# A change to a kernel

A Trainium2 kernel in raw Bass. Each change is traced through the code before it is run; then its result is given, and at the end why.

## The inputs

The reference program's inputs, by name, type and shape:

~~~text
x: float32 [6250, 256]
src: int32 [100000]
dst: int32 [100000]
L0_gnn_W_in: float32 [256, 256]
L0_gnn_b_in: float32 [256]
L0_gnn_W_out: float32 [256, 256]
L0_gnn_b_out: float32 [256]
L0_gnn_W_ih: float32 [768, 512]
L0_gnn_b_ih: float32 [768]
L0_gnn_W_hh: float32 [768, 256]
L0_gnn_b_hh: float32 [768]
L0_ffn_router_w1: float32 [256, 128]
L0_ffn_router_b1: float32 [128]
L0_ffn_router_w2: float32 [128, 6]
L0_ffn_router_b2: float32 [6]
L0_ffn_expert_w1: float32 [6, 256, 256]
L0_ffn_expert_b1: float32 [6, 256]
L0_ffn_expert_w2: float32 [6, 256, 256]
L0_ffn_expert_b2: float32 [6, 256]
L0_ffn_expert_w3: float32 [6, 256, 256]
L0_ffn_expert_b3: float32 [6, 256]
~~~

## The kernel

This version passes the check below. Parts that the changes do not touch are left out, as marked.

~~~python
from contextlib import ExitStack
import concourse.bass as bass
from concourse import mybir
F32 = mybir.dt.float32
F32R = mybir.dt.float32r
F16 = mybir.dt.float16
I32 = mybir.dt.int32
U16 = mybir.dt.uint16
U32 = mybir.dt.uint32
ALU = mybir.AluOpType
ACT = mybir.ActivationFunctionType
AX_X = mybir.AxisListType.X
P = 128
NODES = 6250
EDGES = 100000
D = 256
NB = 50
NP = NB * P
NS = 784
HS = NS // 2
HALF = 64
RADIX = 64
LO_SCALE = 2048.0
BATCH = 4
RINGS = 4
RING = BATCH * RINGS
WIDE_RING = 32
OH = 8
# ... lines 29 to 35 stand in the diff
SETS = 4
SORT_BUFS = GROUP * SETS
COUNT_GROUPS = -(-NB // GROUP)
PLACE_GROUPS = NB // 2
GROUPS = COUNT_GROUPS + PLACE_GROUPS
SORT_GROUPS = SORTED_TILES // GROUP
COUNT_LOW = (4, 6, 8, 10, 12)
PLACE_LOW = (1, 3, 5, 7, 9)
STEPS = NS + 4
# ... lines 45 to 50 stand in the diff
LB = 5
GATE_STEPS = 4
NORM_STEPS = 2 + 3 + 3 * ROOT_STEPS
FFN_STEPS = 13
PLACE_STEPS = 10
LN_GROUPS = NB // LB
NE = 6
BIAS_ROWS = 36
G3 = 3 * D
CREDIT = 2
MORE = TILES - VISITS * VISIT_TILES
SPLIT_PAIRS = (0, 8, 16, MORE // 2, NB // 2)
SPLIT_WEIGHTS = (0, 1, 2, 2, 2)
ROW = D + 8
REGION_COLS = NP // P
LIST_PARTS = 3
LIST_COLS = LIST_PARTS * P
STREAMS = 4
ITERS = 54
BODIES = -(-ITERS // STREAMS)
LEAD = 96
assert TILES <= NS and NS % BATCH == 0 and (EDGES >> 7) // BATCH == BATCHES - 1
assert BODIES % 2 == 0 and (2 * NODES - NE) // (2 * P) + NE <= ITERS and NE * REGION_COLS + 1 <= LIST_COLS
assert 2 * ITERS + (NE - 1) * REGION_COLS - 2 * (NP // (2 * P)) + 1 <= LIST_COLS
assert MORE == NB - 3 and SORT_GROUPS % SETS == 0 and NB % 4 == 2
def gnn_moe_program(nc, x, edges, w, out, table, lists, means, routed):
    ctx = ExitStack()
    with ctx:
        def sb(name, shape, dt):
            return ctx.enter_context(nc.sbuf_tensor(name, shape, dt))
        def sem(name):
            return ctx.enter_context(nc.semaphore(name))
        pairs = [ctx.enter_context(nc.psum_tensor(f"bank{i}", [P, 2, 512], F32)) for i in range(4)]
        banks = [pairs[i // 2][:, i % 2, :] for i in range(8)]
        iota_cols = sb("iota_cols", [P, STEPS], F16)
        iota_bucket = sb("iota_bucket", [P, NB], F32)
        ones_col = sb("ones_col", [P, 1], F16)
        zeros16 = sb("zeros16", [P, 512], F16)
        ident = sb("ident", [P, P], F32)
        REGION = 38272
        region_at = -(-nc.sbuf_base // 32) * 32
        sb("region", [P, REGION], F32)
        LIVE = 27008
        at = {"sort": 0, "dense": 0, "live": LIVE, "over": 0}
        def carve(user, shape, dt=F32, twin=False):
            words = 1
            for n in shape:
                words *= n
            words = words // 2 if dt == F16 else words
            words = -(-words // 8) * 8
            offset = region_at + 4 * at[user]
            at[user] += words
            assert at[user] <= REGION, (user, at[user])
            views = [nc.alloc_sbuf_tensor_at(f"{user}_{at[user]}{mark}", [P, *shape], dt_, offset=offset)[:]
                     for mark, dt_ in (("", dt), ("_low", F32R))[0:2 if twin else 1]]
            return views if twin else views[0]
        def over(offset, shape, dt=F32):
            at["over"] += 1
            return nc.alloc_sbuf_tensor_at(f"over_{at['over']}", [P, *shape], dt, offset=offset)[:]
        def twin_sb(name, shape):
            offset = -(-nc.sbuf_base // 32) * 32
            whole = sb(name, shape, F32)
            return whole, nc.alloc_sbuf_tensor_at(name + "_low", shape, F32R, offset=offset)
        ones_wide = carve("sort", [HS])
        iota_down = carve("sort", [NB])
        pad_position = carve("sort", [1])
        lower = carve("sort", [P], F16)
        pick_row = carve("sort", [256], F16)
        lower_bucket = carve("sort", [P], F16)
        spread_row = carve("sort", [NB, P], F16)
        key = carve("sort", [2, NS], I32)
        scratch = [carve("sort", [NS], I32) for i in range(3)]
        valid = carve("sort", [NS], F32)
        bucket = carve("sort", [NS], F16)
        prefix = carve("sort", [NS], F32)
        base_digits = carve("sort", [NS], F16)
        bucket_base = sb("bucket_base", [P, 1], F32)
        base_digit = sb("base_digit", [P, 2], F32)
        base_row = carve("sort", [2 * HALF])
        count_digits = sb("count_digits", [P, 2], F16)
        bucket_i = sb("bucket_i", [P, 4], I32)
# ... lines 132 to 142 stand in the diff
        late = at["live"]
        step_gap = carve("live", [NS])
        first_slot = sb("first_slot", [P, 2], F32)
        first_place = sb("first_place", [P, 2], F32)
        first_batch = sb("first_batch", [1, 2, 64], I32)
        first_row = carve("sort", [64], I32)
        ones16 = sb("ones16", [NB, P], F16)
        bucket_key = sb("bucket_key", [P, NB + 1], F32)
        node_key = sb("node_key", [P, 2, P], F32)
# ... lines 152 to 158 stand in the diff
        ln_x = [carve("norm", [LB, D]) for _ in range(2)]
        assert at["norm"] <= LIVE - sort_words
        late_at = region_at + 4 * late
        ln_h = [over(late_at + 4 * k * LB * D, [LB, D]) for k in range(2)]
        ln_split = [over(late_at + 4 * (2 + k) * LB * D, [LB, 2 * D], F16) for k in range(2)]
        assert late + 4 * LB * D <= at["live"]
        gather_row = [gather_row_0, sb("gather_row_1", [P, NS], I32)]
        receiver = [receiver_0, sb("receiver_1", [P, NS], F32)]
        neg_mean, square_sum, rstd, rstd_plus, rstd_big, mean_scaled, mean_big, root_a, root_b = [
            sb(n, [P, NB + 1], F32) for n in ("neg_mean", "square_sum", "rstd", "rstd_plus", "rstd_big", "mean_scaled",
                                              "mean_big", "root_a", "root_b")]
        spread_base = sb("spread_base", [P, NB], F16)
        ring_at = -(-nc.sbuf_base // 32) * 32
        ring = sb("ring", [P, RING, 2 * D], F16)
        rings = (ring[:], over(region_at + 4 * LIVE, [WIDE_RING, 2 * D], F16))
        ring_slots = (RING, WIDE_RING)
        inv_count = sb("inv_count", [P, 4], F32)
        hi_mean = sb("hi_mean", [P, D], F32)
        mean_b = sb("mean_b", [P, D], F32)
        has_edge = sb("has_edge", [P, NB], F32)
        w_gate_at = -(-nc.sbuf_base // 32) * 32
        w_gate, gate_lo = twin_sb("w_gate", [P, 6, G3])
        gate_bias = sb("gate_bias", [4, G3 + D], F32)
        ring_words = ring[:].rearrange("p a b -> p (a b)").bitcast(F32)
        w_ih_raw = ring_words[:, 0:4 * G3].rearrange("p (a b) -> p a b", a=4)
        w_conv = ring_words[:, 4 * G3:4 * G3 + 4 * D].rearrange("p (a b) -> p a b", a=4)
        b_conv = sb("b_conv", [P, 8], F32)
        r_b1 = sb("r_b1", [P, 1], F32)
        r_w2 = sb("r_w2", [P, NE], F32)
        r_b2 = sb("r_b2", [P, 2, NE], F32)
        e_b1 = sb("e_b1", [P, NE, 2], F32)
        e_b2 = sb("e_b2", [P, NE, 2], F32)
        r_w1 = carve("dense", [2, P])
        e_b3 = carve("dense", [NE, D])
        e_w = [carve("dense", [NE, 2, D]) for _ in range(3)]
        gate_hi_at = region_at + 4 * at["dense"]
# ... lines 195 to 197 left out
        onehot_node = carve("dense", [OH, BATCH, P], F16)
        x_t_at = region_at + 4 * at["dense"]
# ... lines 200 to 203 left out
        assert at["dense"] <= LIVE - sort_words
        tile_hi, tile_lo = carve("dense", [6, P], F32R), carve("dense", [6, P], F32R)
        work_at = region_at + 4 * at["dense"]
        decode_rooms = (decode_work, [over(work_at + 4 * k * NS, [NS], I32) for k in range(3)])
        step_gaps = (step_gap, over(work_at + 12 * NS, [NS]))
        work_end = at["dense"] + 4 * NS
# ... lines 210 to 217 left out
        row_hot = carve("dense", [4, 2, P], F16)
        col_hot = carve("dense", [4, LIST_COLS], F16)
        assert work_end <= at["dense"]
        coefs = carve("dense", [2, ROW - D])
        live_rows = carve("dense", [2 * NE])
        ones_square = carve("dense", [P], F16)
        rank_lower = carve("dense", [P], F16)
        chosen = carve("dense", [2 * NE], F16)
# ... lines 226 to 229 left out
        assert at["dense"] <= LIVE
        rows = over(gate_hi_at, [2, STREAMS, 2, ROW])
        feat_T, hidden_T = [over(ring_at + 4 * k * STREAMS * 4 * P, [STREAMS, 2, 2 * P]) for k in range(2)]
        w_stage = over(w_gate_at, [STREAMS, 2, 2, D])
        result = over(x_t_at, [STREAMS, 2, D])
        trash = carve("dense", [ITERS, 2])
        part_lane = carve("dense", [LIST_PARTS, 2])
        list_T = carve("dense", [LIST_PARTS, 2 * P], F16)
        list_pick = carve("dense", [LIST_PARTS, ITERS, 2], F16)
# ... lines 239 to 279 left out
        ring_landed = [[sem(f"ring_landed{d}_{i}") for i in range(ring_slots[d] // BATCH)] for d in range(2)]
        store_landed = [sem(f"store_landed{i}") for i in range(2)]
        rows_in = [[sem(f"rows_in{i}_{k}") for k in range(STREAMS)] for i in range(2)]
        N_CONSTS = 21
        sums, counts = (banks[4], banks[6]), (banks[5], banks[7])
        sort_hi, sort_lo = banks[0:2], banks[2:4]
# ... lines 286 to 291 left out
        def four(bank):
            return bank[:].rearrange("p (a b) -> p a b", a=4)
# ... lines 294 to 297 left out
        def _(pool):
            g = nc.gpsimd
            c = S["consts"]
            g.iota(iota_cols[:], [[1, STEPS]], base=0, channel_multiplier=0,
# ... lines 302 to 339 left out
            g.affine_select(out=spread_base[:], in_=spread_base[:], compare_op=ALU.not_equal, fill=float(RADIX),
# ... lines 341 to 346 left out
            for t_ in range(SORTED_TILES, NS):
                g.indirect_dma_start(
                    out=lists[0][:], out_offset=bass.IndirectOffsetOnAxis(ap=list_at[:, t_:t_ + 1], axis=0),
                    in_=payload[:, 0, t_:t_ + 1], in_offset=None,
# ... lines 351 to 375 left out
            for d in range(2):
                pool.wait_ge(S["decoded"], 2 * d + 1)
                for i in range(TILES):
# ... lines 379 to 384 left out
                    g.indirect_dma_start(
                        out=rings[d][:, i % ring_slots[d], :], out_offset=None, in_=table[:],
                        in_offset=bass.IndirectOffsetOnAxis(ap=gather_row[d][:, i:i + 1], axis=0),
# ... lines 388 to 421 left out
        def _(sp):
# ... lines 423 to 455 left out
            sp.wait_ge(scatter_landed, (NS - SORTED_TILES) * 16)
# ... lines 457 to 477 left out
        def _(act):
# ... lines 479 to 547 left out
            def slot_steps(d, t, out_):
                a.activation(out_, iota_half, ACT.Sign, scale=-1.0, bias=slot_of[d][:, bass.ds(t, 1)]
# ... lines 550 to 552 left out
            with act.Fori(0, SORT_GROUPS // SETS) as r:
                for g_ in range(SETS):
                    act.wait_ge(S["sort_used"], r * SETS + (g_ + 1))
                    act.sem_inc(S["turn"], 1)
                    for k in ACT_TILES:
                        slot_steps(0, r * SORT_BUFS + (g_ * GROUP + k), slot_step[:, g_ * GROUP + k, :])
# ... lines 559 to 564 left out
            def visit_step(j, b, past):
# ... lines 566 to 568 left out
                slot_steps(1, at_ * VISIT_TILES + (past + 1),
                           slot_step[:, bass.ds(at_ * GROUP % SORT_BUFS + 1, 1), :].rearrange("p a m -> p (a m)"))
# ... lines 571 to 747 left out
        @block.vector
        def _(v):
            e = nc.vector
            steps = [0]
            def step(ins):
                steps[0] += 1
                ins.then_inc(S["dve_step"], 1)
                v.wait_ge(S["dve_step"], steps[0])
            v.sem_inc(S["merged"], 4)
            v.wait_ge(S["edges_in"], 16)
            def inverse_root(chain, y, variance, v_, t_, parts=1):
                chain(e.tensor_scalar(v_, variance, 1.0 / parts, EPS, ALU.mult, ALU.add))
                chain(e.tensor_single_scalar(t_.bitcast(I32), v_.bitcast(I32), 1, ALU.arith_shift_right))
                chain(e.tensor_scalar(y.bitcast(I32), t_.bitcast(I32), -1.0, float(ROOT_SEED), ALU.mult, ALU.add))
                for _ in range(ROOT_STEPS):
                    chain(e.tensor_tensor(t_, y, y, ALU.mult))
                    chain(e.scalar_tensor_tensor(out=t_, in0=t_, scalar=-0.5, in1=v_, op0=ALU.mult, op1=ALU.mult))
                    chain(e.scalar_tensor_tensor(out=y, in0=t_, scalar=1.5, in1=y, op0=ALU.add, op1=ALU.mult))
            def row_scales():
                v.wait_ge(S["ln_stats"], LN_GROUPS)
                inverse_root(step, rstd[:], square_sum[:], root_a[:], root_b[:], D)
                e.tensor_scalar(rstd_plus[:], rstd[:], 1.0, None, ALU.add)
                e.tensor_scalar(rstd_big[:], rstd[:], LO_SCALE, None, ALU.mult)
                step(e.tensor_tensor(mean_scaled[:], neg_mean[:], rstd[:], ALU.mult))
                e.tensor_scalar(mean_big[:], mean_scaled[:], LO_SCALE, None, ALU.mult).then_inc(S["rows_scaled"], 1)
            def low_rows(s_):
                k = s_ % 2
                v.wait_ge(S["hi_ready"], s_ + 1)
                e.tensor_tensor(ln_split[k][:, :, D:2 * D], ln_h[k], ln_split[k][:, :, 0:D], ALU.subtract
                                ).then_inc(S["split_ready"], 1)
            def positions(d):
                u0 = d * GROUPS
                k_, v_ = key[:, d, :], key[:, 1 - d, :]
                s0, s1, s2 = scratch
                step(e.tensor_single_scalar(s0, k_, 7, ALU.arith_shift_right))
                e.tensor_copy(bucket, s0)
# ... lines 784 to 795 stand in the diff
                step(e.tensor_scalar(position, iota_cols[:, 0:NS], float(P), pad_position[:, 0:1], ALU.mult, ALU.add))
                def onehot(b, k, number=iota_bucket):
                    e.tensor_scalar(slot_step[:, onehot_at + k, 0:NS], bucket, number[:, b], None, ALU.is_equal
                                    ).then_inc(S["onehot_ready"], 1)
                for g_ in range(COUNT_GROUPS):
                    v.wait_ge(S["onehot_used"], u0 + g_ + 1)
                    for b in range(g_ * GROUP, min(g_ * GROUP + GROUP, NB)):
                        onehot(slice(b, b + 1), b % (2 * GROUP), iota_down)
                    if d == 1 and g_ in COUNT_LOW:
                        low_rows(COUNT_LOW.index(g_))
                v.wait_ge(S["onehot_used"], u0 + COUNT_GROUPS + 2)
                for h in range(2):
                    cols = slice(h * HS, h * HS + HS)
                    step(e.tensor_tensor_scan(prefix[:, cols], ones_wide, banks[h][:, 0:HS],
                                              prefix[:, HS - 1:HS] if h else 0.0, ALU.mult, ALU.add))
                step(e.tensor_copy(bucket_i[:, 0:1], prefix[:, NS - 1:NS]))
                e.tensor_single_scalar(bucket_i[:, 1:2], bucket_i[:, 0:1], 7, ALU.arith_shift_right)
                step(e.tensor_single_scalar(bucket_i[:, 2:3], bucket_i[:, 0:1], P - 1, ALU.bitwise_and))
                e.tensor_copy(count_digits[:], bucket_i[:, 1:3]).then_inc(S["slots16_ready"], 1)
                v.wait_ge(S["slot_prefix_ready"], d + 1)
                step(e.tensor_copy(base_row[0:1, :], banks[7][0:1, 0:2 * HALF]))
                step(e.scalar_tensor_tensor(out=first_row[0:1, 0:NB], in0=base_row[0:1, 0:NB], scalar=float(P),
                                            in1=base_row[0:1, HALF:HALF + NB], op0=ALU.mult, op1=ALU.add))
                e.tensor_single_scalar(first_batch[0:1, d, 0:NB], first_row[0:1, 0:NB],
                                       7 + BATCH.bit_length() - 1, ALU.arith_shift_right)
                step(e.tensor_copy(base_digit[:], banks[6][:, 0:2]))
                step(e.scalar_tensor_tensor(out=bucket_base[:], in0=base_digit[:, 0:1], scalar=float(P),
                                            in1=base_digit[:, 1:2], op0=ALU.mult, op1=ALU.add))
                step(e.tensor_copy(bucket_i[:, 0:1], bucket_base[:]))
                e.tensor_single_scalar(bucket_i[:, 1:2], bucket_i[:, 0:1], 7, ALU.arith_shift_right)
                step(e.tensor_single_scalar(bucket_i[:, 2:3], bucket_i[:, 0:1], P - 1, ALU.bitwise_and))
                e.tensor_copy(first_slot[:, d:d + 1], bucket_i[:, 1:2])
                e.tensor_copy(first_place[:, d:d + 1], bucket_i[:, 2:3])
                for h in range(2):
                    cols = slice(h * HS, h * HS + HS)
                    step(e.scalar_tensor_tensor(out=s0[:, cols], in0=prefix[:, cols], scalar=bucket_base[:, 0:1],
                                                in1=banks[h][:, 0:HS], op0=ALU.add, op1=ALU.subtract))
                e.tensor_single_scalar(s1[0:HALF], s0[0:HALF], 6, ALU.arith_shift_right)
                step(e.tensor_single_scalar(s1[HALF:P], s0[HALF:P], RADIX - 1, ALU.bitwise_and))
                e.tensor_copy(base_digits, s1).then_inc(S["base_ready"], 1)
                def merge(k, pair, m):
                    e.copy_predicated(two(position), two(slot_step[:, onehot_at + k, 0:NS].bitcast(U16)),
                                      pairs[pair][:, :, 0:HS]).then_inc(S["merged"], 1)
                    v.wait_ge(S["merged"], m)
                for b in range(4):
                    onehot(slice(b, b + 1), b)
                for h_ in range(PLACE_GROUPS):
                    for b in (2 * h_ + 4, 2 * h_ + 5):
                        if b < NB:
                            onehot(slice(b, b + 1), b % 8)
                    v.wait_ge(S["onehot_used"], u0 + COUNT_GROUPS + 3 + h_)
                    for b in (2 * h_, 2 * h_ + 1):
                        merge(b % 8, b % 4, d * NB + b + 5)
                    if d == 1 and h_ in PLACE_LOW:
                        low_rows(len(COUNT_LOW) + PLACE_LOW.index(h_))
                step(e.tensor_copy(s0, position))
                e.tensor_single_scalar(s1, s0, 7, ALU.arith_shift_right)
                step(e.tensor_single_scalar(s2, s0, P - 1, ALU.bitwise_and))
                if d == 0:
                    e.scalar_tensor_tensor(out=list_at, in0=s2, scalar=float(2 * NS), in1=s1,
                                           op0=ALU.mult, op1=ALU.add).then_inc(S["list_at_ready"], 1)
                    v.wait_ge(S["list_at_ready"], 1)
                e.tensor_copy(slot_of[d], s1)
                step(e.tensor_copy(row_of[d], s2))
# ... lines 860 to 878 stand in the diff
                    v.wait_ge(S["node_onehot_used"], at_ + (OH + 1 - SETS))
                    v.sem_inc(S["turn"], 1)
                    if more is not None:
                        visit_sort(at_ * VISIT_TILES + more, VISIT_TILES, at_)
                    for i in range(VISIT_TILES):
                        visit_sort(at_ * VISIT_TILES + past + i, i, at_)
            def decode(d):
                s0, s1, s2 = decode_rooms[d]
                gap_ = step_gaps[d]
                if d == 0:
                    v.wait_ge(S["table_stored"], LN_GROUPS)
                e.tensor_scalar(onehot_bucket[0:NB, 0, :], iota_cols[0:NB, 0:NS], first_slot[0:NB, d:d + 1], None,
                                ALU.is_gt)
                e.tensor_scalar(onehot_bucket[0:NB, 1, :], iota_cols[0:NB, 0:NS], first_slot[0:NB, d:d + 1], None,
                                ALU.is_equal)
                step(e.tensor_scalar(row_mark[0:NB, :], iota_cols[0:NB, 0:P], first_place[0:NB, d:d + 1], None,
                                     ALU.is_ge))
                v.sem_inc(S["owners_marked"], 1)
                v.wait_ge(S["sort_summed"], d + 1)
                if d == 0:
                    v.wait_ge(S["list_in"], 16)
                def each(parts, make):
                    for h, a_, b_ in parts:
                        ins = make(h, a_, b_, slice(h * HS + a_, h * HS + b_))
                    step(ins)
                def difference(parts, out_, bank, scale):
                    each(parts, lambda h, a_, b_, cols: e.tensor_scalar(
                        gap_[:, cols], bank[h][:, a_ + 1:b_ + 1], scale, None, ALU.mult))
                    each(parts, lambda h, a_, b_, cols: e.scalar_tensor_tensor(
                        out=out_[:, cols], in0=bank[h][:, a_:b_], scalar=scale, in1=gap_[:, cols],
                        op0=ALU.mult, op1=ALU.subtract))
                for n_, parts in enumerate((((0, 0, LEAD),), ((0, LEAD, HS), (1, 0, HS)))):
                    cols = slice(n_ * LEAD, NS if n_ else LEAD)
                    difference(parts, s0, sort_lo, 0.5)
                    if d == 0:
# ... lines 914 to 920 stand in the diff
                for h in range(2):
                    cols = slice(h * HS, h * HS + HS)
                    step(e.scalar_tensor_tensor(out=receiver[d][:, cols], in0=owners[h][:, 0:HS],
                                                scalar=float(KEY), in1=s2[:, cols], op0=ALU.mult, op1=ALU.add))
                v.sem_inc(S["receivers_ready"], 1)
                v.wait_ge(S["decoded"], 2 * d + 2)
            with v.Fori(0, SORT_GROUPS // SETS) as r:
                for g_ in range(SETS):
                    v.wait_ge(S["sort_used"], r * SETS + (g_ + 1))
# ... lines 930 to 937 stand in the diff
                lo = v.value_load(first_batch[0:1, d, bass.ds(j, 1)], min_val=0, max_val=BATCHES - 1)
                hi = v.value_load(first_batch[0:1, d, bass.ds(j + 1, 1)], min_val=0, max_val=BATCHES - 1)
                e.tensor_scalar(node_key[:, k, :], iota_cols[:, 0:P], bucket_key[:, bass.ds(j, 1)], None, ALU.add
                                ).then_inc(S["key_ready"], 1)
                v.wait_ge(S["key_ready"], j + (d * NB + 1))
                v.sem_inc(S["turn"], 1)
                def visit(b):
                    at_ = b + j
                    v.wait_ge(S["node_onehot_used"], at_ + (d * VISITS + 1))
                    v.sem_inc(S["turn"], 1)
                    e.tensor_tensor(
                        onehot_node[:, bass.ds((at_ + d * VISITS) % OH, 1), :, :].rearrange("p a s m -> p (a s) m"),
                        receiver[d][:, bass.ds(b * BATCH, BATCH)].rearrange("p (s o) -> p s o", o=1
                                                                            ).to_broadcast([P, BATCH, P]),
                        node_key[:, k:k + 1, :].to_broadcast([P, BATCH, P]),
                        ALU.is_equal).then_inc(S["node_onehot_ready"], 1)
                    return at_
                at_ = visit(lo)
                visit_tiles(d, at_, past, j if more else None)
                return lo, hi, visit
            def more_onehots(d, begun, past=0):
                lo, hi, visit = begun
                v.sem_inc(S["turn"], 1)
                with v.If(hi > lo):
                    with v.Fori(lo + 1, hi + 1) as b:
                        at_ = visit(b)
                        visit_tiles(d, at_, past)
            def bucket_mean(d, j, k, dest):
                v.wait_ge(S["bucket_done"], j + (d * NB + 1))
                e.tensor_scalar(has_edge[:, bass.ds(j, 1)], counts[k][:, 0:1], 1.0, None, ALU.min)
                e.tensor_scalar(inv_count[:, 0:1], counts[k][:, 0:1], 1.0, LO_SCALE, ALU.max, ALU.mult
                                ).then_inc(S["inv_step"], 1)
                v.wait_ge(S["inv_step"], j + (d * NB + 1))
                e.reciprocal(inv_count[:, 1:2], inv_count[:, 0:1]).then_inc(S["inv_ready"], 1)
                v.wait_ge(S["inv_ready"], j + (d * NB + 1))
                v.wait_ge(S["hi_mean_ready"], j + (d * NB + 1))
# ... lines 974 to 990 left out
            def split_low(first, last):
                for i_ in range(first, last):
                    hi_, lo_, raw = weights[i_]
                    v.wait_ge(S["high_ready"], i_ + 1)
                    e.tensor_tensor(lo_, raw, hi_.bitcast(F32), ALU.subtract).then_inc(S["low_ready"], 1)
# ... lines 996 to 1013 left out
            def tile_a_low(r, o):
                v.wait_ge(S["tile_a_hi"], r * 2 + (o + 1))
                e.tensor_tensor(tile_lo[:, 0:4, :], four(rz_bank), tile_hi[:, 0:4, :].bitcast(F32),
                                ALU.subtract).then_inc(S["tile_a_ready"], 1)
# ... lines 1018 to 1032 left out
            def tile_b(r, o):
# ... lines 1034 to 1040 left out
                e.tensor_tensor(tile_lo[:, 4:6, :], turned_b, tile_hi[:, 4:6, :].bitcast(F32), ALU.subtract
                                ).then_inc(S["tile_b_ready"], 1)
            def new_rows(r, o, between=None):
# ... lines 1044 to 1057 left out
                next_(e.tensor_tensor(new_t, new_t, h_t[:, jj, :], ALU.subtract))
# ... lines 1059 to 1064 left out
                assert n["gate_step"] == GATE_STEPS
# ... lines 1066 to 1072 left out
            def normalise(q):
# ... lines 1074 to 1082 left out
                assert n["norm_step"] == NORM_STEPS
# ... lines 1084 to 1087 left out
                for jj in range(2):
                    ins = e.tensor_scalar(xn[:, jj, 0:D], x1[:, jj, :], ln_pair_mv[:, jj, 0:1],
                                          ln_pair_root[:, 0, jj:jj + 1], ALU.subtract, ALU.mult)
                ins.then_inc(S["xn_ready"], 1)
            def route(q, tail=False):
# ... lines 1093 to 1100 left out
                e.tensor_tensor(logits[:], logits[:], per_tile(rt[:, 0:2]).to_broadcast([P, 2, NE]), ALU.subtract
# ... lines 1102 to 1111 left out
                e.tensor_tensor(rt[:, 8:10], top[:, :, 1], top[:, :, 0], ALU.subtract
# ... lines 1113 to 1118 left out
                e.tensor_tensor(coef_two[:], iota_bucket[:, 0:NE].rearrange("p (a b e) -> p a b e", a=1, b=1
                                                                            ).to_broadcast([P, 2, 2, NE]),
                                rt[:, 16:20].rearrange("p (a b o) -> p a b o", a=2, o=1).to_broadcast([P, 2, 2, NE]),
                                ALU.is_equal)
# ... lines 1123 to 1138 left out
                assert n["ffn_step"] == FFN_STEPS, n
# ... lines 1140 to 1153 left out
            def places_split(l):
                def next_(ins):
                    link(ins, "place_step", l * PLACE_STEPS)
                next_(e.tensor_tensor(place_two[:, 1, :], place_sum[:], place_two[:, 0, :], ALU.subtract))
                next_(e.tensor_copy(place_i[:, 0, :], place_two[:].rearrange("p a b -> p (a b)")))
                next_(e.tensor_single_scalar(place_i[:, 1, :], place_i[:, 0, :], 7, ALU.arith_shift_right))
                next_(e.tensor_single_scalar(place_i[:, 2, :], place_i[:, 0, :], P - 1, ALU.bitwise_and))
                next_(e.tensor_copy(place_at[:], place_i[:, 1:3, :]))
                assert n["place_step"] == PLACE_STEPS
            def list_onehots(l):
                v.wait_ge(S["list_used"], l + 1)
                v.sem_inc(S["turn"], 1)
                for c in range(2):
                    for tt in range(2):
                        k = c * 2 + tt
                        for half, pay in ((0, iota_lag[:, bass.ds(l * 2 + tt, 1)]), (1, lane_plus[:, 0:1])):
                            e.tensor_scalar(row_hot[:, k, half, :], iota_cols[:, 0:P], place_at[:, 1, k:k + 1], pay,
                                            ALU.is_equal, ALU.mult)
                        ins = e.tensor_scalar(col_hot[:, k, :], iota_cols[:, 0:LIST_COLS], place_at[:, 0, k:k + 1],
                                              None, ALU.is_equal)
# ... lines 1174 to 1178 left out
            def next_key(j, k):
                e.tensor_scalar(node_key[:, k, :], iota_cols[:, 0:P], bucket_key[:, bass.ds(j, 1)], None, ALU.add
                                ).then_inc(S["key_ready"], 1)
            def node_onehots(j, k, lo, hi):
                v.wait_ge(S["key_ready"], j + (NB + 1))
                v.sem_inc(S["turn"], 1)
                def visit(b):
# ... lines 1186 to 1188 left out
                    e.tensor_tensor(
# ... lines 1190 to 1193 left out
                        ALU.is_equal).then_inc(S["node_onehot_ready"], 1)
# ... lines 1195 to 1249 left out
            def expert_tables():
# ... lines 1251 to 1258 left out
                step(e.tensor_single_scalar(tiles, zero_i, 8, ALU.arith_shift_right))
                step(e.tensor_copy(count, tiles))
                step(e.tensor_tensor_scan(ends, one, count, 0.0, ALU.mult, ALU.add))
                e.tensor_scalar(weight, count, -2.0, float(REGION_COLS), ALU.mult, ALU.add)
                e.tensor_scalar(start_, iota_cols[:, 0:ITERS], 2.0, 1.0, ALU.mult, ALU.add)
                step(e.tensor_tensor(past, iota_cols[:, 0:ITERS].rearrange("p (o i) -> p o i", o=1
# ... lines 1265 to 1272 left out
                for n_ in range(LIST_PARTS):
                    for h in range(2):
                        ins = e.tensor_scalar(list_pick[:, n_, :, h], column, part_lane[:, n_, h:h + 1], None,
                                              ALU.is_equal)
# ... lines 1277 to 1284 left out
            step(e.scalar_tensor_tensor(out=list_sum, in0=list_gap, scalar=float(P),
                                        in1=pick_bank[:, 2 * ITERS:4 * ITERS], op0=ALU.mult, op1=ALU.add))
            step(e.scalar_tensor_tensor(out=list_gap, in0=list_sum, scalar=0.0,
                                        in1=trash.rearrange("p a b -> p (a b)"), op0=ALU.is_equal, op1=ALU.mult))
# ... lines 1289 to 1330 left out
        def _(pe):
# ... lines 1332 to 1337 left out
            def fold_weights():
                pe.wait_ge(S["fold_in"], 11 * 16)
                bc = b_conv[:].rearrange("p (a c m) -> p a c m", a=2, c=2)
                for bank, lo_, hi_ in ((banks[0], 0, 2 * D), (banks[1], 2 * D, G3)):
                    for n_ in range(4):
                        ins = t.matmul(bank[0:2, 0:hi_ - lo_], bc[:, n_ // 2, n_ % 2, :], w_ih_raw[:, n_, lo_:hi_],
# ... lines 1344 to 1354 left out
            for d in range(2):
# ... lines 1356 to 1363 left out
                def count_buckets(buckets, buffers, ready):
                    for b, k in zip(buckets, buffers):
                        pe.wait_ge(S["onehot_ready"], ready + k)
                        for h in range(2):
                            ins = t.matmul(banks[h][:, 0:HS], pick_row[:, bass.ds(b + (P - NB), P)],
                                           slot_step[:, onehot_at + k, h * HS:h * HS + HS], start=False, stop=False,
                                           skip_group_check=True)
                    ins.then_inc(S["onehot_used"], 1)
                with pe.Fori(0, COUNT_GROUPS // 2) as r:
                    for g_ in range(2):
                        ks = range(g_ * GROUP, g_ * GROUP + GROUP)
                        count_buckets([r * (2 * GROUP) + k for k in ks], ks, r * (2 * GROUP) + (q0 + 1))
                done = COUNT_GROUPS // 2 * 2 * GROUP
                count_buckets(range(done, NB), range(NB - done), q0 + done + 1)
                if d == 1:
                    pe.wait_ge(S["fold_done"], 1)
                pe.wait_ge(S["slots16_ready"], d + 1)
                t.matmul(banks[6][:, 0:2], lower_bucket, count_digits[:], start=True, stop=True)
                for n_ in range(2):
                    ins = t.matmul(banks[7][0:1, n_ * HALF:n_ * HALF + HALF], count_digits[:, n_:n_ + 1],
                                   lower_bucket[:, 0:HALF], start=True, stop=True)
                ins.then_inc(S["slot_prefix_ready"], 1)
                pe.wait_ge(S["base_ready"], d + 1)
                if d == 0:
                    pe.wait_ge(S["spread_ready"], 4)
                def place_bucket(b, k, pair, ready):
                    pe.wait_ge(S["onehot_ready"], ready)
                    for h in range(2):
                        o = banks[2 * pair + h][:, 0:HS]
                        cols = slice(h * HS, h * HS + HS)
                        t.matmul(o, lower, slot_step[:, onehot_at + k, cols], start=True, stop=False)
                        ins = t.matmul(o, spread_row[:, b, :].rearrange("p a m -> p (a m)"),
                                       base_digits[:, cols], start=False, stop=True)
                    return ins
                with pe.Fori(0, NB // 8) as r:
                    for h_ in range(4):
                        pe.wait_ge(S["merged"], r * 8 + (d * NB + 2 * h_ + 2))
                        for i in (2 * h_, 2 * h_ + 1):
                            ins = place_bucket(bass.ds(r * 8 + i, 1), i, i % 4, r * 8 + (q0 + NB + i + 1))
                        ins.then_inc(S["onehot_used"], 1)
                for h_ in range(NB // 8 * 4, PLACE_GROUPS):
                    pe.wait_ge(S["merged"], d * NB + 2 * h_ + 2)
                    for b in (2 * h_, 2 * h_ + 1):
# ... lines 1407 to 1413 stand in the diff
                return ins
            def clear_sort():
                for bank in (*sort_hi, *sort_lo):
                    t.matmul(bank[:, 0:HS + 1], zeros16[:, 0:P], zeros16[:, 0:HS + 1], start=True, stop=False,
                             skip_group_check=True)
            pe.wait_ge(S["merged"], 2 * NB + 4)
            clear_sort()
            with pe.Fori(0, SORT_GROUPS // SETS) as r:
                for g_ in range(SETS):
                    for i in range(GROUP):
                        k = g_ * GROUP + i
                        pe.wait_ge(S["sort_ready"], r * SORT_BUFS + (k + 1))
# ... lines 1426 to 1432 stand in the diff
                pe.wait_ge(S["owners_marked"], d + 1)
                for h in range(2):
                    t.matmul(owners[h][:, 0:HS], ones16[:], onehot_bucket[0:NB, 0, h * HS:h * HS + HS],
                             start=True, stop=False)
                    ins = t.matmul(owners[h][:, 0:HS], row_mark[0:NB, :], onehot_bucket[0:NB, 1, h * HS:h * HS + HS],
                                   start=False, stop=True)
                ins.then_inc(S["owners_summed"], 1)
            def sort_tile(t, i, at_):
                pe.wait_ge(S["sort_ready"], t + (SORTED_TILES + 1))
# ... lines 1442 to 1449 stand in the diff
            pe.sem_inc(S["sort_summed"], 1)
            mark_owners(0)
            pe.wait_ge(S["decoded"], 2)
            clear_sort()
            pe.wait_ge(S["receivers_ready"], 1)
            def bucket_batches(d, j, count):
                pe.sem_inc(S["turn"], 1)
                return [pe.value_load(first_batch[0:1, d, bass.ds(j + i, 1)], min_val=0, max_val=BATCHES - 1)
                        for i in range(count)]
            def bucket_sum(d, j, k=0, more=False, ends=None):
                lo, hi = ends if ends is not None else bucket_batches(d, j, 2)
                pe.wait_ge(S["evac_done"], j + (d * (NB + 1) + 1))
                t.matmul(sums[k][:, :], zeros16[:, 0:P], zeros16[:], start=True, stop=False,
                         skip_group_check=True)
                t.matmul(counts[k][:, 0:1], zeros16[:, 0:P], ones_col[:], start=True, stop=False,
                         skip_group_check=True)
                def visit(b, frees):
                    at_ = b + j
                    pe.wait_ge(S["node_onehot_ready"], at_ + (d * VISITS + 1))
                    pe.wait_ge(S["rows_landed"], b + (d * BATCHES + 1))
                    pe.sem_inc(S["turn"], 1)
                    parts = ring_slots[d] // BATCH
                    buf, part = (at_ + d * VISITS) % OH, b % parts
                    batches = rings[d].rearrange("p (r s) m -> p r (s m)", r=parts)
                    hots = onehot_node[:].rearrange("p r s m -> p r (s m)")
                    for q in range(BATCH):
                        oh = hots[:, bass.ds(buf, 1), q * P:q * P + P].rearrange("p a m -> p (a m)")
                        rows = batches[:, bass.ds(part, 1), q * 2 * D:(q + 1) * 2 * D].rearrange("p a m -> p (a m)")
                        summed = t.matmul(sums[k][:, :], oh, rows, start=False, stop=False, skip_group_check=True)
                        ins = t.matmul(counts[k][:, 0:1], oh, ones_col[:], start=False, stop=False,
                                       skip_group_check=True)
                        if q == BATCH - 1 and frees:
                            summed.then_inc(S["slot_done"], BATCH)
                    if d == 0:
                        for i in range(VISIT_TILES):
                            ins = sort_tile(at_ * VISIT_TILES + (past + i), i, at_)
# ... lines 1486 to 1544 left out
            def n_products(r, o, part):
                if part == 0 and o > 0:
                    pe.wait_ge(S["pre_new_ready"], r * 2 + o)
                for n_ in (range(4), range(4, 6))[part]:
                    src_, wt = order[n_]
                    cols = slice(D, 2 * D) if wt >= 4 else slice(0, D)
                    product(n_bank[:, cols], (tile_hi[:, src_, :], tile_lo[:, src_, :]),
# ... lines 1552 to 1591 left out
            def clear_list():
                for bank, n_ in ((banks[6], 2), (banks[7], 1)):
                    t.matmul(bank[:, 0:n_ * 2 * P], zeros16[:, 0:P], zeros16[:, 0:n_ * 2 * P], start=True, stop=False,
# ... lines 1595 to 1641 left out
            for half in range(2):
                for n_ in range(LIST_PARTS):
                    ins = t.matmul(pick_bank[:, half * 2 * ITERS:(half + 1) * 2 * ITERS],
                                   list_T[:, n_, half * P:half * P + P],
# ... lines 1646 to 1703 left out
def kernel(**inputs):
# ... lines 1705 to 1715 left out
    g = {n.split("_", 1)[1]: _np.asarray(a) for n, a in inputs.items() if n.startswith("L0_")}
# ... lines 1717 to 1731 left out
    table = nc.dram_tensor("split_rows", (NP, 2 * D), F16, kind="Internal").ap()
# ... lines 1733 to 1738 left out
~~~

## The check

Each version is built for the chip and then run in the instruction-level simulator with its race detector on. The run must end, and the outputs must be finite and agree with the reference within bounds. A version can fail by a data race, a semaphore race, a deadlock, NaN or inf, wrong values, a read of memory that it has not written, or a refusal by the build. The simulator fills memory that was never written with NaN and refuses most reads of bytes that still belong to an earlier tile.

## Change 1, to the kernel above

~~~diff
--- before.py
+++ after.py
@@ -29,7 +29,7 @@
 BATCHES = NS // BATCH
 VISITS = BATCHES - 1 + NB
 KEY = 256
-SORTED_TILES = 448
+SORTED_TILES = 480
 TILES = -(-EDGES // P)
 VISIT_TILES = 3
 GROUP = 4
@@ -45,6 +45,7 @@
 ACT_TILES = (1, 3)
 LIST = 2 * NS * P
 SENTINEL = 8191
+OFFSET = 2048
 EPS = 1e-5
 ROOT_SEED = 0x5F3759DF
 ROOT_STEPS = 3
@@ -132,11 +133,13 @@
         carve("live", [GROUP * (STEPS // 2 + P)])
         sort_words = (SORT_BUFS - GROUP) * (STEPS // 2 + P)
         slot_step = over(region_at + 4 * (LIVE - sort_words), [SORT_BUFS, STEPS], F16)
-        row_payload = over(region_at + 4 * (LIVE - sort_words + SORT_BUFS * STEPS // 2), [SORT_BUFS, 2 * P], F16)
+        row_words_at = region_at + 4 * (LIVE - sort_words + SORT_BUFS * STEPS // 2)
+        row_word = over(row_words_at, [SORT_BUFS, P])
+        row_digit = over(row_words_at, [SORT_BUFS, 2 * P], F16).rearrange("p s (m h) -> p s h m", h=2)
         onehot_at = SORT_BUFS // 2
         iota_half = carve("live", [STEPS], F16)
         position = carve("sort", [NS], F32)
-        slot_of, row_of, pay_hi, pay_lo = [[carve(user, [NS]) for user in ("sort", "live")] for _ in range(4)]
+        slot_of, row_of, pay_word = [[carve(user, [NS]) for user in ("sort", "live")] for _ in range(3)]
         list_at = carve("sort", [NS], I32)
         payload = carve("sort", [2, NS], I32)
         raw_list = list_at
@@ -152,7 +155,7 @@
         gather_row_0 = carve("live", [NS], I32)
         receiver_0 = carve("live", [NS])
         decode_work = [carve("live", [NS], I32) for _ in range(3)]
-        assert 4 * (at["live"] - LIVE) - 2 * 4 * NS >= WIDE_RING * 4 * D
+        assert 4 * (at["live"] - LIVE) >= WIDE_RING * 4 * D
         onehot_bucket = carve("live", [2, NS], F16)
         row_mark = carve("live", [P], F16)
         at["norm"] = at["sort"]
@@ -784,12 +787,13 @@
                 e.tensor_scalar(valid, k_, float(SENTINEL), None, ALU.is_lt)
                 step(e.tensor_single_scalar(s1, k_, P - 1, ALU.bitwise_and))
                 step(e.scalar_tensor_tensor(out=s2, in0=v_, scalar=256.0, in1=s1, op0=ALU.mult, op1=ALU.add))
-                step(e.scalar_tensor_tensor(out=payload[:, d, :], in0=s2, scalar=1.0, in1=valid,
+                step(e.scalar_tensor_tensor(out=payload[:, d, :], in0=s2, scalar=OFFSET + 1.0, in1=valid,
                                             op0=ALU.add, op1=ALU.mult))
                 e.tensor_single_scalar(s0, payload[:, d, :], 11, ALU.arith_shift_right)
                 step(e.tensor_single_scalar(s1, payload[:, d, :], 2047, ALU.bitwise_and))
-                e.tensor_copy(pay_hi[d], s0)
-                step(e.tensor_copy(pay_lo[d], s1))
+                digits = pay_word[d].bitcast(F16).rearrange("p (n h) -> p n h", h=2)
+                e.tensor_copy(digits[:, :, 1], s0)
+                step(e.tensor_copy(digits[:, :, 0], s1))
                 if d == 0:
                     v.wait_ge(S["consts"], N_CONSTS)
                     e.tensor_scalar(iota_half, iota_cols[:], -0.5, None, ALU.add).then_inc(S["half_ready"], 1)
@@ -860,19 +864,16 @@
             positions(0)
             row_scales()
             positions(1)
-            def sort_step(d, t, i, rows_, slots):
-                for half, pay in ((0, pay_hi[d]), (1, pay_lo[d])):
-                    ins = e.tensor_scalar(rows_(half), iota_cols[:, 0:P],
-                                          row_of[d][:, bass.ds(t, 1)], pay[:, bass.ds(t, 1)],
-                                          ALU.is_equal, ALU.mult)
+            def sort_step(d, t, i, words, slots):
+                ins = e.tensor_scalar(words, iota_cols[:, 0:P], row_of[d][:, bass.ds(t, 1)],
+                                      pay_word[d][:, bass.ds(t, 1)], ALU.is_equal, ALU.mult)
                 if not (i == 1 or (d == 0 and i in ACT_TILES)):
                     ins = e.tensor_scalar(slots, iota_cols[:], slot_of[d][:, bass.ds(t, 1)], 2.0,
                                           ALU.is_le, ALU.mult)
                 ins.then_inc(S["sort_ready"], 1)
             def visit_sort(t, i, at_):
                 buf = at_ * GROUP % SORT_BUFS + i
-                sort_step(1, t, i, lambda half: row_payload[:, bass.ds(buf, 1), half * P:half * P + P
-                                                            ].rearrange("p a m -> p (a m)"),
+                sort_step(1, t, i, row_word[:, bass.ds(buf, 1), :].rearrange("p a m -> p (a m)"),
                           slot_step[:, bass.ds(buf, 1), :].rearrange("p a m -> p (a m)"))
             def visit_tiles(d, at_, past, more=None):
                 if d == 0:
@@ -914,7 +915,8 @@
                         step(e.tensor_tensor(s0[:, cols], s0[:, cols], raw_list[:, cols], ALU.add))
                     difference(parts, s2, sort_hi, 1024.0)
                     step(e.tensor_tensor(s1[:, cols], s2[:, cols], s0[:, cols], ALU.add))
-                    e.tensor_single_scalar(gather_row[d][:, cols], s1[:, cols], 8, ALU.arith_shift_right
+                    step(e.tensor_scalar(s2[:, cols], s1[:, cols], float(OFFSET), float(OFFSET), ALU.max, ALU.subtract))
+                    e.tensor_single_scalar(gather_row[d][:, cols], s2[:, cols], 8, ALU.arith_shift_right
                                            ).then_inc(S["decoded"], 1)
                 step(e.tensor_single_scalar(s2, s1, 255, ALU.bitwise_and))
                 v.wait_ge(S["owners_summed"], d + 1)
@@ -930,8 +932,7 @@
                     v.sem_inc(S["turn"], 1)
                     for i in range(GROUP):
                         k = g_ * GROUP + i
-                        sort_step(0, r * SORT_BUFS + k, i, lambda half: row_payload[:, k, half * P:half * P + P],
-                                  slot_step[:, k, :])
+                        sort_step(0, r * SORT_BUFS + k, i, row_word[:, k, :], slot_step[:, k, :])
             decode(0)
             def first_onehots(d, j, k, more=False, past=0):
                 v.sem_inc(S["turn"], 1)
@@ -1407,7 +1408,7 @@
                         ins = place_bucket(slice(b, b + 1), b % 8, b % 4, q0 + NB + b + 1)
                     ins.then_inc(S["onehot_used"], 1)
             def sort_products(rows_, slots):
-                for bank, half in ((sort_hi, 0), (sort_lo, 1)):
+                for bank, half in ((sort_hi, 1), (sort_lo, 0)):
                     for h in range(2):
                         ins = t.matmul(bank[h][:, 0:HS + 1], rows_(half), slots(h), start=False, stop=False,
                                        skip_group_check=True)
@@ -1426,7 +1427,7 @@
                         if i in ACT_TILES:
                             pe.wait_ge(S["column_ready"], r * (len(ACT_TILES) * SETS)
                                        + (g_ * len(ACT_TILES) + ACT_TILES.index(i) + 1))
-                        ins = sort_products(lambda half: row_payload[:, k, half * P:half * P + P],
+                        ins = sort_products(lambda half: row_digit[:, k, half, :],
                                             lambda h: slot_step[:, k, h * HS:h * HS + HS + 1])
                     ins.then_inc(S["sort_used"], 1)
             def mark_owners(d):
@@ -1442,8 +1443,7 @@
                 if i == 1:
                     pe.wait_ge(S["column_ready"], at_ + (SORT_GROUPS * len(ACT_TILES) + 1))
                 buf = at_ * GROUP % SORT_BUFS + i
-                return sort_products(lambda half: row_payload[:, bass.ds(buf, 1), half * P:half * P + P
-                                                              ].rearrange("p a m -> p (a m)"),
+                return sort_products(lambda half: row_digit[:, bass.ds(buf, 1), half, :].rearrange("p a m -> p (a m)"),
                                      lambda h: slot_step[:, bass.ds(buf, 1), h * HS:h * HS + HS + 1
                                                          ].rearrange("p a m -> p (a m)"))
             pe.wait_ge(S["sort_used"], SORT_GROUPS + SETS)
~~~

### Trace

1. The hunks in order.
- `SORTED_TILES` goes from 448 to 480, so `SORT_GROUPS` is 120 and 304 tiles are scattered.
- `OFFSET = 2048` is new.
- `row_payload` becomes two views of the same bytes: `row_word` (F32) and `row_digit` (F16, step 2).
- `pay_hi` and `pay_lo` become `pay_word`.
- The ring assert loses `2 * 4 * NS`.
- The payload gets `OFFSET + 1.0`, and its digits go into the halves of `pay_word`.
- `sort_step` writes one fp32 word per column instead of two fp16 halves.
- `decode` subtracts the offset through `s2` before the shift.
- The PE half indices swap, and its reads use `row_digit`.

2. Counts for 480. The assert `SORT_GROUPS % SETS == 0` gives 120 % 4 = 0. The DVE, ACT and PE loops each run 30 trips. On trip 0, `k` is 0..15 and PE waits for `sort_ready` 1..16. On trip 15 the waits are 241..256. On trip 29 they are 465..480. The second direction starts at `t + (SORTED_TILES + 1)`, which is 481. The column waits are based on `SORT_GROUPS * len(ACT_TILES)` = 240, and ACT makes 30*4*2 = 240 increments. Scatter covers `range(480, 784)`, 304 DMAs, and SP waits for `(NS - SORTED_TILES) * 16` = 4864. Every printed place is derived from the constant, so tiles 0..479 are sorted once and the others scattered once.

3. Row buffer bytes. `sort_words` = 12*(394+128) = 6264. `slot_step` starts at word LIVE-6264 and takes 16*394 = 6304, so the row area starts at LIVE+40. `row_word` takes 16*128 = 2048 words and ends at LIVE+2088, exactly the first live carve of 4*522. The F16 view is 16*256 elements, also 2048 words. No growth.

4. Is the fp32 word a safe carrier? `digits[:, :, 1]` is the upper half and holds hi = payload >> 11. For a valid edge the payload is at least 2049, so hi >= 1 and the upper half is at least 0x3C00. The word is then a normal fp32 number. The largest payload is about 6249*256+127+2049 = 1,601,920, so hi is 782. That is exact in fp16, and its bits near 0x621C are far from the NaN exponent in fp32. lo <= 2047 is also exact. An invalid edge gives payload 0 and word 0. Without the offset, hi = 0 with a nonzero lo would have been a subnormal; the line `scalar=OFFSET + 1.0` closes that.

5. Does the product keep the bits? `ALU.is_equal, ALU.mult` gives 1.0*word or 0.0*word in fp32, into an fp32 output. The first is exact for a normal number and the second is +0, whose halves are both zero. The two pointer scalars `row_of` and `pay_word` are both F32, meeting the Trainium skill's VectorE rule that two scalars share a dtype.

6. Halves and banks. PE now pairs `(sort_hi, 1), (sort_lo, 0)`, matching hi in `h=1` and lo in `h=0`. `row_digit` is rearranged `(m h) -> h m`, so m steps 2 elements. With `bass.ds(buf, 1)` the `a` dimension has stride 256 = 2*128, so `(a m)` merges. The stationary operand is fp16 in SBUF with step 2, within the column step range that the skill's weight load page gives.

7. PSUM magnitude. A row receives at most 784 payloads; lo contributes at most 2047*2*784 = 3.2M and hi 782*2*784 = 1.23M. Both are below 2^24. Differences scaled by 0.5 and 1024.0 give lo and hi*2048 exactly, since scaling by a power of two does not round.

8. Writing and reading `pay_word`. Two strided copies write both halves, the second under `step`. The step that follows completes after the first copy on the same queue, and the sorting readers come after the rest of `positions`. No byte of the word is left unwritten. The copies read `s0` and `s1` after the stepped mask, as the two removed copies did.

9. Decode. s1 = payload. 2048 is 8*256, so `s1 & 255` is still the local receiver + 1. The gather row is `(max(s1, 2048) - 2048) >> 8`. For a sender 6249 and local 127, 1,601,920 - 2048 = 1,599,872 and the shift gives 6249. An empty slot gives 0, row 0, key 0. A scattered tile carries the same offset through `payload[:, 0, ...]`, and each slot receives one source, so the offset occurs once. The new instruction is stepped before the shift reads `s2`, and `s2` was consumed by the stepped add before that.

10. The shift that reads `s2` only increments `decoded`, and after the second part `step(e.tensor_single_scalar(s2, s1, 255, ...))` overwrites `s2`. Is that a race? Both are VectorE instructions. The Trainium skill describes VectorE as strict FIFO, with the next operation starting only after the pipe empties, and its warning about no wait concerns a read after a write. Here the earlier instruction is the reader and its inputs are consumed before the writer's results emerge. The exception of early starts needs care, but the write of element i trails the FIFO stream of an earlier reader over the same columns. Part 0 reads columns 0..95 while part 1 writes 96..783, so that pair is disjoint. How the race detector treats such a same-queue pair is not printed; this is the residual point.

11. The weakened ring assert. Live words now are: rows 0..2088, `iota_half` to 2488, `slot_of` 3272, `row_of` 4056, `pay_word` 4840, `step_gap` 5624, `gather_row_0` 6408, `receiver_0` 7192, `decode_work` 7976, 8760, 9544. The wide ring takes 32*256 = 8192 words, so it now enters `decode_work[1]` by 216 words, where before it stopped at 8192 < 8760. Its bytes fit: 38176 >= 32768. `onehot_bucket` begins at 9544, clear of the ring.

12. Who touches `decode_work[1]` when the ring is filled? Pool waits `S["decoded"]` for 2*1+1 = 3 before the first `rings[1]` gather. Value 3 comes from the first part of `decode(1)`, behind all of `decode(0)` on VectorE. `decode(0)` stepped its last `receiver` write and waited for `decoded` 2. `decode(1)` uses `over(work_at + ...)` and `step_gaps[1]`, both in the dense area. No printed line reads `decode_work` later. The shifted `receiver_0` and `gather_row_0` lay under the ring before too.

13. The norm overlays. `late` falls from 5624 to 4840, and `pay_word[1]` ends at 4840, so the ln buffers do not reach it. The assert needs 5120 words after `late`; the live end is at 4840+784*5+1568-784+848 = 10392, and 10392-4840 = 5552. `sort` shrinks, so its norm assert only loosens.

14. Weighing. Arithmetic, views, counts and overlaps close. The riskiest new access is the ring over `decode_work[1]`, closed by `pool.wait_ge(S["decoded"], 2 * d + 1)`; next is the overwrite of `s2` behind its reader, ordered by the VectorE queue. The forecast is a pass.

Verdict before the run: it passes the check (chance of passing: 84 in 100).

### Result

The version read memory that it had not written, or went out of bounds.

~~~text
RuntimeError: Attempt to read data for sbuf tensor over_3_68 (id: 35) accessed memory that's potentially conflicting with
  - over_2_67 (line 110, 
~~~

## Trying a fix

The helper `over` numbers its tensors: `slot_step` is the first, `row_word` the second, `row_digit` the third. The message therefore says that a read of `row_digit` (`over_3_68`, id 35) met bytes belonging to `row_word` (`over_2_67`). Line 110 belongs to that second tensor; the text is cut after it. `sort_step` writes words through `row_word`, and PE, after `sort_ready`, reads them through `row_digit`. Both were allocated at `row_words_at`, and a second allocation is not a view of the first. The change's `row_digit = over(...)` line set this off. A repair must give writer and reader one tensor with two dtypes. Deriving `row_digit` by `bitcast` at its definition serves both PE readers. `pay_word` already does this with `digits`, so it needs no mending.

~~~diff
--- before.py
+++ after.py
@@ -136,5 +136,6 @@
         row_words_at = region_at + 4 * (LIVE - sort_words + SORT_BUFS * STEPS // 2)
         row_word = over(row_words_at, [SORT_BUFS, P])
-        row_digit = over(row_words_at, [SORT_BUFS, 2 * P], F16).rearrange("p s (m h) -> p s h m", h=2)
+        row_digit = row_word.rearrange("p s m -> p (s m)").bitcast(F16).rearrange(
+            "p (s m h) -> p s h m", s=SORT_BUFS, h=2)
         onehot_at = SORT_BUFS // 2
         iota_half = carve("live", [STEPS], F16)
~~~

The words and digits now belong to one tensor, so PE reads bytes that the same tensor wrote. The flat view has 16*128 words, or 4096 halves, with the same strides 256, 1 and 2 as before, and takes no space. New is a runtime `bass.ds` slice of a bitcast view. The sort stopped before `decode`, so the overwrite of `s2` behind its reader and the ring over `decode_work[1]` are still untried; both look ordered. Chance of passing: 77 in 100.

The patched version failed with a data race.

~~~text
RaceCondition: Single-core race (core 0)
WRITE(live_36552_84) without proper synchronization with prior op READ(live_36552_84) which is DVE instruction #1145, but this WRITE is only synchronized with DVE instructions through #1144.
Prior Instruction I-10523 : DVE TensorScalarPtr wait:S[dve_step]>=74 out=[dt.int32@live_33416_80_set+96:[[784, 128], [1, 688]]] in=[dt.int32@live_36552_84_set+96:[[784, 128], [1, 688]], 8] op0=AluOpType.arith_shift_right reverse0=False op1=AluOpType.bypass reverse1=False apply_transpose=False is_tensor_scalar_addr=False is_scalar_tensor_tensor=False is_tensor_tensor_scan=False negate_second_output=False  update:S[decoded]++1
[cut]
~~~

### A second try, on top of the first

The first fault is gone: the sort read its digits and the run reached `decode(0)`. A race that the first fault hid now shows; step 10 of the trace left it open. `live_36552` is `decode_work[2]`, that is `s2`, and `live_33416` is `gather_row_0`. The printed instruction, the prior READ #1145, is the second part's shift: offset 96, 688 columns, updating `decoded`. The conflicting WRITE is cut off, but by the code it is `step(e.tensor_single_scalar(s2, s1, 255, ...))`. The last wait before it covers only the stepped offset subtraction, #1144. Before the change the shift read `s1`. The new subtraction into `s2` set this off. The repair needs a wait or another destination: `s0` is free after its stepped add and not written again in `decode`.

~~~diff
--- before.py
+++ after.py
@@ -917,6 +917,6 @@
                     difference(parts, s2, sort_hi, 1024.0)
                     step(e.tensor_tensor(s1[:, cols], s2[:, cols], s0[:, cols], ALU.add))
-                    step(e.tensor_scalar(s2[:, cols], s1[:, cols], float(OFFSET), float(OFFSET), ALU.max, ALU.subtract))
-                    e.tensor_single_scalar(gather_row[d][:, cols], s2[:, cols], 8, ALU.arith_shift_right
+                    step(e.tensor_scalar(s0[:, cols], s1[:, cols], float(OFFSET), float(OFFSET), ALU.max, ALU.subtract))
+                    e.tensor_single_scalar(gather_row[d][:, cols], s0[:, cols], 8, ALU.arith_shift_right
                                            ).then_inc(S["decoded"], 1)
                 step(e.tensor_single_scalar(s2, s1, 255, ALU.bitwise_and))
~~~

The shift now reads `s0`, which nothing in `decode` overwrites afterwards, and the masked write to `s2` follows only stepped readers. The two parts use disjoint columns. `s0` lies under the wide ring, but `decode(0)` ends by waiting for `decoded` 2 and Pool gathers into that ring after 3. The second direction uses another room. Still untried are the `bass.ds` reads of the bitcast view in the visits and the ring over `decode_work[1]`. Chance of passing: 82 in 100.

The patched version passed the check.

The passing run confirms both repairs together; the race report had already shown the first letting the sort proceed. The first only quiets the check, since addresses and order stay the same. The second cures the race by removing the overwrite, with no wait added and nothing given up. The patched version was not run on a chip. "not written again in `decode`" is true only column by column: the second part's `difference(parts, s0, ...)` writes other columns.

## Why change 1 failed

Two rules decide. By the message and the check's stated refusal, bytes are, for most reads, to be read through the tensor that wrote them, or a view of it. `row_payload` met this under one name. By the code, a chip would read the right bytes through either name; only the checker objects (not run on a chip).

By the race report, queue order alone does not clear an overwrite behind an unstepped reader. Formerly the shift read `s1`, which the mask also only reads.

The trace in hindsight. Step 1 called `row_word` and `row_digit` two views of the same bytes, but they are two allocations. Step 3 carried that on. It recorded that `row_word` and the F16 view occupy the same 2048 words and closed with "No growth". It assumed that equal addresses made the two `over` calls one buffer. Step 6 then checked halves and strides of `row_digit` without asking who writes under that name.

The printed code showed it: `over` calls `nc.alloc_sbuf_tensor_at` with a fresh name each time. The same diff retypes `pay_word[d].bitcast(F16)`, and older lines read `hi_.bitcast(F32)`. Step 14 repeated the error when it said that the views close.

Step 10 found the second pair, judged it ordered, and left only the race detector's view of it open. It rested the order on the next operation starting only after the pipe empties; it named early starts as an exception but did not settle it, and the Trainium skill's VectorE page says an operation that is not held starts earlier. The race report refused that pair, and step 14 had called it ordered by the queue. The report does not show whether a chip would go wrong on that pair. The sums in steps 2, 3, 4, 7 and 11 recount correctly.

To carry over. When one buffer is split into two types over the same bytes, check that writer and reader use one tensor, either of them through a `bitcast` view of it; a second allocation at the same offset is another owner to this simulator, even where the bytes and the semaphores are right. When a compute instruction is given a new source, check that the next writer of that source waits for it, or for a later compute instruction of the reader's engine, even when reader and writer share the engine, where an explicit drain between them serves too.
